# A change to a kernel

A Trainium2 kernel in raw Bass. Each change is traced through the code before it is run; then its result is given, and at the end why.

## The inputs

The reference program's inputs, by name, type and shape:

~~~text
L0_attn_x: float32 [2, 512, 512]
L0_attn_wq: float32 [512, 4096]
L0_attn_wk: float32 [512, 1024]
L0_attn_wv: float32 [512, 1024]
L0_attn_wo: float32 [4096, 512]
L0_ffn_gate_w: int32 [512, 1792]
L0_ffn_gate_z: int32 [4, 1792]
L0_ffn_gate_s: float32 [4, 1792]
L0_ffn_up_w: int32 [512, 1792]
L0_ffn_up_z: int32 [4, 1792]
L0_ffn_up_s: float32 [4, 1792]
L0_ffn_down_w: int32 [1792, 512]
L0_ffn_down_z: int32 [14, 512]
L0_ffn_down_s: float32 [14, 512]
~~~

## The kernel

This version passes the check below.

~~~python
from contextlib import ExitStack
import numpy as np
import concourse.bass as bass
from concourse import mybir
F32 = mybir.dt.float32
F32R = mybir.dt.float32r
I32 = mybir.dt.int32
ALU = mybir.AluOpType
ACT = mybir.ActivationFunctionType
P = 128
BATCH, SEQ, HID = 2, 512, 512
TOK = BATCH * SEQ
KT = HID // P
TT = TOK // P
QB = SEQ // P
NKV, GQ = 8, 4
INTER = 1792
NI = INTER // P
PAIRS = NI // 2
EPS = 1e-5
MASKED = -3.0e38
def wait(eng, sem, count):
    if isinstance(count, int) and count <= 0:
        return
    eng.wait_ge(sem, count)
def three_passes(pe, out, stat, mov, first, last):
    pe.matmul(out, stat[1], mov[0], start=first, stop=False)
    pe.matmul(out, stat[0], mov[1], start=False, stop=False)
    return pe.matmul(out, stat[0], mov[0], start=False, stop=last)
class Shared:
    WORK = 11
    ROPE_AT = 9
    RING, DQ = 3, 2
    def __init__(self, nc, ctx):
        sb = lambda name, shape, dt=F32: ctx.enter_context(nc.sbuf_tensor(name, shape, dt))
        sem = lambda name: ctx.enter_context(nc.semaphore(name))
        self.ident = sb("ident_sb", [P, P])
        self.xt_hi = sb("xt_hi", [P, KT, TOK], F32R)
        self.xt_lo = sb("xt_lo", [P, KT, TOK], F32R)
        self.y = sb("y", [P, TT, HID])
        self.work = sb("work", [P, self.WORK, 512])
        self.w_hi = sb("w_hi", [P, 6, KT, P], F32R)
        self.w_lo = sb("w_lo", [P, 6, KT, P], F32R)
        self.tables = sb("tables", [P, 2, SEQ])
        self.kept = sb("kept", [P, 2, GQ * P])
        self.ps = ctx.enter_context(nc.psum_tensor("ps", [P, 8, 512], F32))
        self.raw_in = [sem(f"ffn_raw_in{s}") for s in range(self.RING)]
        self.zero_off = sem("zero_off")
        self.scaled = sem("scaled")
        self.w_hi_done = sem("ffn_w_hi_done")
        self.w_split = sem("ffn_w_split")
        self.gu_ready = sem("gu_ready")
        self.silu_done = sem("silu_done")
        self.mid_done = sem("mid_done")
        self.y_ready = sem("y_ready")
    def raw(self, s):
        w, z, sc = (self.work[:, 3 * s + i, :] for i in range(3))
        return w.bitcast(I32), z.bitcast(I32), sc
    def dq(self, q):
        return self.work[:, 3 * self.RING + q, :]
    def gate_up(self, pe, e, kind, ks=range(KT)):
        ii, hf = ORDER[e]
        s, cols = FfnWeights.slot_of(kind, ii), slice(hf * 512, (hf + 1) * 512)
        for k in ks:
            last = three_passes(pe, self.ps[:, 2 * (e % 2) + kind, :], (self.w_hi[:, s, k, :], self.w_lo[:, s, k, :]),
                                (self.xt_hi[:, k, cols], self.xt_lo[:, k, cols]), k == 0, k == KT - 1)
        if ks[-1] == KT - 1:
            last.then_inc(self.gu_ready, 1)
    def silu(self, act, n, e):
        act.wait_ge(self.gu_ready, n * 8 + (2 * e + 1))
        wait(act, self.mid_done, n * 4 + (e - 1))
        act.activation(self.tables[:, e % 2, :], self.ps[:, 2 * (e % 2) + GATE, :], ACT.Silu).then_inc(self.silu_done, 1)
    def middle(self, dve, n, e):
        dve.wait_ge(self.gu_ready, n * 8 + (2 * e + 2))
        dve.wait_ge(self.silu_done, n * 4 + (e + 1))
        dve.tensor_tensor(self.kept[:, e % 2, :], self.tables[:, e % 2, :], self.ps[:, 2 * (e % 2) + UP, :],
                          ALU.mult).then_inc(self.mid_done, 1)
GATE, UP, DOWN = 0, 1, 2
ORDER = [(0, 0), (0, 1), (1, 0), (1, 1)]
FIRST = [(GATE, 0), (UP, 0)]
IN_BODY = [(GATE, 1, 0), (UP, 1, 0), (DOWN, 0, 0), (GATE, 0, 1), (UP, 0, 1), (DOWN, 1, 0)]
IN_LAST = [(GATE, 1, 0), (UP, 1, 0), (DOWN, 0, 0), (DOWN, 1, 0)]
BESIDE = [(0,), (1,), (2, 3), (4, 5)]
BESIDE_LAST = [(0,), (1,), (2,), (3,)]
EARLY = 3
EARLY_LOADS = 5
EARLY_PRODUCTS = 2
EARLY_MIDDLES = 2
ZEROED = 4
class FfnWeights:
    def __init__(self, sh, weights):
        self.sh, self.weights = sh, weights
    @staticmethod
    def slot_of(kind, ii):
        return 4 + ii if kind == DOWN else 2 * ii + kind
    @staticmethod
    def index(n, at):
        return n * 6 + (2 + at)
    @staticmethod
    def piece(at):
        return FIRST[at + 2] if at < 0 else IN_BODY[at][:2]
    @staticmethod
    def ring_slot(at):
        return (2 + at) % Shared.RING
    def load(self, eng, n, at, kind, ii, pair):
        sh, s = self.sh, self.ring_slot(at)
        gate_w, gate_z, gate_s, up_w, up_z, up_s, down_w, down_z, down_s = self.weights
        to_w, to_z, to_s = sh.raw(s)
        wait(eng, sh.w_split, self.index(n, at) - sh.RING + 1)
        cols = bass.ds(pair * (2 * P) + ii * P, P)
        if kind == DOWN:
            row = bass.ds(pair * 2 + ii, 1)
            spread = lambda t: t[row, :].rearrange("a c -> (a c)").partition_broadcast(P)
            eng.dma_start(to_w, down_w[cols, :]).then_inc(sh.raw_in[s], 16)
            eng.dma_start(to_z, spread(down_z)).then_inc(sh.raw_in[s], 16)
            eng.dma_start(to_s, spread(down_s)).then_inc(sh.raw_in[s], 16)
        else:
            w, z, sc = (gate_w, gate_z, gate_s) if kind == GATE else (up_w, up_z, up_s)
            cut = lambda t: t.rearrange("p (k c) -> p k c", k=KT)
            eng.dma_start(cut(to_w), w[:, cols].rearrange("(k p) c -> p k c", p=P)).then_inc(sh.raw_in[s], 16)
            eng.dma_start(cut(to_z), z[:, cols].partition_broadcast(P)).then_inc(sh.raw_in[s], 16)
            eng.dma_start(cut(to_s), sc[:, cols].partition_broadcast(P)).then_inc(sh.raw_in[s], 16)
    def dequantise(self, dve, n, at):
        sh, s, q = self.sh, self.ring_slot(at), at % Shared.DQ
        k = self.index(n, at)
        w, z, sc = sh.raw(s)
        dve.wait_ge(sh.raw_in[s], (n * 2 + ((2 + at) // sh.RING + 1)) * 48)
        wait(dve, sh.w_split, k - sh.DQ + 1)
        dve.tensor_tensor(sh.dq(q), w, z, ALU.subtract).then_inc(sh.zero_off, 1)
        dve.wait_ge(sh.zero_off, k + 1)
        dve.tensor_tensor(sh.dq(q), sh.dq(q), sc, ALU.mult).then_inc(sh.scaled, 1)
    def target(self, kind, ii):
        flat = lambda w: w[:, self.slot_of(kind, ii), :, :].rearrange("p k c -> p (k c)")
        return flat(self.sh.w_hi), flat(self.sh.w_lo)
    def hi(self, act, n, at, kind, ii):
        act.wait_ge(self.sh.scaled, self.index(n, at) + 1)
        act.activation(self.target(kind, ii)[0], self.sh.dq(at % Shared.DQ), ACT.Copy).then_inc(self.sh.w_hi_done, 1)
    def lo(self, pool, n, at, kind, ii):
        hi, lo = self.target(kind, ii)
        pool.wait_ge(self.sh.w_hi_done, self.index(n, at) + 1)
        pool.tensor_tensor(lo, self.sh.dq(at % Shared.DQ), hi.bitcast(F32), ALU.subtract).then_inc(self.sh.w_split, 1)
def ffn_block(nc, sh, fw, x, out):
    gu_ready = sh.gu_ready
    with ExitStack() as ctx:
        sb = lambda name, shape, dt=F32: ctx.enter_context(nc.sbuf_tensor(name, shape, dt))
        sem = lambda name: ctx.enter_context(nc.semaphore(name))
        mid = sh.kept
        mid_hi = sb("mid_hi", [P, 2, TOK], F32R)
        mid_lo = sb("mid_lo", [P, 2, TOK], F32R)
        acc = sb("ffn_acc", [P, TT, HID])
        res = sb("res", [P, TT, HID])
        ps = sh.ps
        ps_down = ps[:, 4:8, :]
        gate_of = lambda t: ps[:, t % 4, :]
        silu_done, mid_done = sh.silu_done, sh.mid_done
        mid_hi_done = sem("mid_hi_done")
        mid_split = sem("mid_split")
        down_ready = sem("down_ready")
        acc_done = sem("acc_done")
        res_in = sem("res_in")
        gate_done = sem("gate_done")
        gated = sem("gated")
        last_joined = sem("last_joined")
        joined = sem("joined")
        stored = sem("stored")
        block = ctx.enter_context(nc.Block())
        def pieces(n, last, e):
            if last:
                return [(at, *IN_LAST[at]) for at in BESIDE_LAST[e]]
            return [(at, *IN_BODY[at]) for at in BESIDE[e] if not (first(n) and at < EARLY)]
        def first(n):
            return isinstance(n, int) and n == 0
        def over_pairs(eng, body):
            body(0, False)
            with eng.Fori(1, PAIRS - 1) as n:
                body(n, False)
            body(PAIRS - 1, True)
        @block.sync
        def _(sp):
            def body(n, last):
                for e in range(4):
                    for at, kind, ii, ahead in pieces(n, last, e):
                        if first(n) and at < EARLY_LOADS:
                            continue
                        fw.load(sp, n, at, kind, ii, n + ahead if ahead else n)
            over_pairs(sp, body)
            sp.dma_start(res[:, :, :], x.rearrange("(t p) h -> p t h", p=P)).then_inc(res_in, 16)
            for t in range(TT):
                if t < TT - 1:
                    sp.wait_ge(joined, t + 1)
                else:
                    sp.wait_ge(last_joined, 1)
                sp.dma_start(out[t * P:(t + 1) * P, :], res[:, t, :]).then_inc(stored, 16)
            sp.wait_ge(stored, 16 * TT)
        @block.tensor
        def _(pe):
            def gate_up(n, e):
                ii = ORDER[e][0]
                for kind in (GATE, UP):
                    wait(pe, sh.w_split, (fw.index(n, kind) if ii else fw.index(n, kind - 3)) + 1)
                    if kind == GATE:
                        wait(pe, silu_done, n * 4 + (e - 1))
                    else:
                        wait(pe, mid_done, n * 4 + (e - 1))
                    sh.gate_up(pe, e, kind)
            def down(after, t, last=False):
                pe.wait_ge(mid_split, after * 4 + (-1 if t < TT // 2 else 0))
                pe.wait_ge(sh.w_split, fw.index(after, -3 if last else -1) + 1)
                pe.wait_ge(acc_done, after * TT + (ZEROED - TT + t - 4 + 1))
                for ii in range(2):
                    done = three_passes(pe, ps_down[:, t % 4, :],
                                        (mid_hi[:, ii, t * P:(t + 1) * P], mid_lo[:, ii, t * P:(t + 1) * P]),
                                        fw.target(DOWN, ii), ii == 0, ii == 1)
                done.then_inc(down_ready, 1)
            def body(n, last):
                for e in range(EARLY_PRODUCTS if first(n) else 0, 4):
                    gate_up(n, e)
                    if e < 2:
                        for t in range(4 * e, 4 * e + 4):
                            down(n, t)
            over_pairs(pe, body)
            for t in range(TT):
                down(PAIRS, t, True)
        @block.scalar
        def _(act):
            def hi_of_mid(n, e):
                ii, hf = ORDER[e]
                act.wait_ge(mid_done, n * 4 + (e + 1))
                if e < 2 and not first(n):
                    act.wait_ge(down_ready, n * TT - (TT - 4 * (e + 1)))
                act.activation(mid_hi[:, ii, hf * 512:(hf + 1) * 512], mid[:, e % 2, :], ACT.Copy).then_inc(mid_hi_done, 1)
            def body(n, last):
                for e in range(4):
                    split = pieces(n, last, e)
                    for at, kind, ii, _ahead in split[:1]:
                        fw.hi(act, n, at, kind, ii)
                    if not first(n) or e >= EARLY_MIDDLES:
                        sh.silu(act, n, e)
                    for at, kind, ii, _ahead in split[1:]:
                        fw.hi(act, n, at, kind, ii)
                    hi_of_mid(n, e)
            over_pairs(act, body)
            for t in range(TT):
                act.wait_ge(acc_done, ZEROED + TT * (PAIRS - 1) + t + 1)
                wait(act, gated, t - 3)
                act.activation(gate_of(t), acc[:, t, :], ACT.Silu).then_inc(gate_done, 1)
        @block.gpsimd
        def _(pool):
            def split_mid(n, e):
                ii, hf = ORDER[e]
                pool.wait_ge(mid_hi_done, n * 4 + (e + 1))
                cols = slice(hf * 512, (hf + 1) * 512)
                pool.tensor_tensor(mid_lo[:, ii, cols], mid[:, e % 2, :], mid_hi[:, ii, cols].bitcast(F32),
                                   ALU.subtract).then_inc(mid_split, 1)
            def body(n, last):
                for e in range(4):
                    for at, kind, ii, _ahead in pieces(n, last, e):
                        fw.lo(pool, n, at, kind, ii)
                    split_mid(n, e)
            for t in range(0, TT, TT // ZEROED):
                pool.memset(acc[:, t:t + TT // ZEROED, :], 0.0).then_inc(acc_done, 1)
            over_pairs(pool, body)
            for t in range(TT - 1):
                if t == 0:
                    pool.wait_ge(res_in, 16)
                pool.wait_ge(gated, t + 1)
                pool.tensor_tensor(res[:, t, :], acc[:, t, :], res[:, t, :], ALU.add).then_inc(joined, 1)
        @block.vector
        def _(dve):
            def accumulate(after, t):
                dve.wait_ge(down_ready, after * TT + (t + 1 - TT))
                dve.tensor_tensor(acc[:, t, :], ps_down[:, t % 4, :], acc[:, t, :], ALU.add).then_inc(acc_done, 1)
            def gate(t):
                dve.wait_ge(gate_done, t + 1)
                dve.tensor_tensor(acc[:, t, :], gate_of(t), sh.y[:, t, :], ALU.mult).then_inc(gated, 1)
            def body(n, last):
                for e in range(4):
                    for at, _kind, _ii, _ahead in pieces(n, last, e):
                        fw.dequantise(dve, n, at)
                    if not first(n) or e >= EARLY_MIDDLES:
                        wait(dve, mid_split, n * 4 + (e - 1))
                        sh.middle(dve, n, e)
                    if e < 2 and not first(n):
                        for t in range(4 * e, 4 * e + 4):
                            accumulate(n, t)
                if first(n):
                    dve.wait_ge(acc_done, ZEROED)
            dve.wait_ge(sh.y_ready, NKV * TT)
            dve.tensor_tensor(sh.y[:, TT - 1, :], ps[:, 7, :], sh.y[:, TT - 1, :], ALU.add)
            over_pairs(dve, body)
            for t in range(TT):
                accumulate(PAIRS, t)
                if t >= 1:
                    gate(t - 1)
            gate(TT - 1)
            dve.wait_ge(res_in, 16)
            dve.wait_ge(gated, TT)
            dve.tensor_tensor(res[:, TT - 1, :], acc[:, TT - 1, :], res[:, TT - 1, :], ALU.add).then_inc(last_joined, 1)
def attention_block(nc, sh, fw, x, wq, wk, wv, wo, cos_in, sin_in, causal_in, keep_in, ident_in):
    K_, Q_, V_, WO_ = 0, 1, 5, 6
    NPIECE = 10
    RING = 5
    UNITS = NKV * BATCH
    ident, xt_hi, xt_lo, y, w_hi, w_lo = sh.ident, sh.xt_hi, sh.xt_lo, sh.y, sh.w_hi, sh.w_lo
    raw = [sh.work[:, s, :] for s in range(RING)]
    roped = sh.work[:, Shared.ROPE_AT:Shared.ROPE_AT + 2, :]
    roped_first = [sh.work[:, Shared.ROPE_AT + row, :] for row in (0, 1, -4, -3)]
    direct = sh.work[:, Shared.ROPE_AT - 2:Shared.ROPE_AT, :]
    xin = y
    PROJ = 7
    TURN = 6
    with ExitStack() as ctx:
        sb = lambda name, shape, dt=F32: ctx.enter_context(nc.sbuf_tensor(name, shape, dt))
        sem = lambda name: ctx.enter_context(nc.semaphore(name))
        q_hi = sb("q_hi", [P, 2, GQ, SEQ], F32R)
        q_lo = sb("q_lo", [P, 2, GQ, SEQ], F32R)
        v_t = sb("v_t", [P, SEQ])
        v_hi = sb("v_hi", [P, 2, QB, P], F32R)
        v_lo = sb("v_lo", [P, 2, QB, P], F32R)
        probs = sb("probs", [P, GQ, P])
        o_hi = sb("o_hi", [P, 2, GQ, P], F32R)
        o_lo = sb("o_lo", [P, 2, GQ, P], F32R)
        k_hi = sb("k_hi", [P, 2, SEQ], F32R)
        k_lo = sb("k_lo", [P, 2, SEQ], F32R)
        pt_hi = sb("pt_hi", [P, 2, GQ * P], F32R)
        pt_lo = sb("pt_lo", [P, 2, GQ * P], F32R)
        wo_hi = sb("wo_hi", [P, 2 * GQ * HID], F32R)
        wo_lo = sb("wo_lo", [P, 2 * GQ * HID], F32R)
        cos, sin = sh.tables[:, 0, :], sh.tables[:, 1, :]
        kept = sh.kept
        causal = sb("causal_sb", [P, P])
        keep = sb("keep_sb", [P, 2, P])
        neg_max = sb("neg_max", [P, GQ])
        total = sb("total", [P, GQ])
        waited = sb("waited", [P, 1])
        preload = sb("preload", [P, 2])
        inv = sb("inv", [P, GQ])
        stats = sb("stats", [P, TT, 6])
        mv = sb("mv", [P, TT, 2])
        var, root, r0, r2, corr, rstd = (sb(name, [P, TT]) for name in ("var", "root", "r0", "r2", "corr", "rstd"))
        ps = sh.ps
        ps_proj = ps[:, 0:3, :]
        ps_pt = ps[:, 3, :]
        ps_score = ps[:, 4:6, :].rearrange("p a (h w c) -> p (a h) w c", h=2, w=2)
        ps_o = ps[:, 6, :]
        ps_y = ps[:, 7, :]
        x_in = [sem(f"x_in{t}") for t in range(TT)]
        ident_ld = sem("ident_ld")
        stat_done = sem("stat_done")
        var_done = sem("var_done")
        root_done = sem("root_done")
        newton = sem("newton")
        xn_done = sem("xn_done")
        turned = sem("turned")
        xt_hi_done = sem("xt_hi_done")
        xt_done = sem("xt_done")
        centred = sem("centred")
        rope_sum = sem("rope_sum")
        y_zeroed = sem("y_zeroed")
        table_in = sem("table_in")
        raw_in = [sem(f"att_raw_in{s}") for s in range(RING)]
        w_hi_done = sem("w_hi_done")
        w_split = sem("w_split")
        proj_ready = sem("proj_ready")
        proj_drained = sem("proj_drained")
        v_hi_done = sem("v_hi_done")
        sin_done = sem("sin_done")
        cos_done = sem("cos_done")
        rope_hi = sem("rope_hi")
        rope_split = sem("rope_split")
        scores_ready = sem("scores_ready")
        folded = sem("folded")
        max_done = sem("max_done")
        exp_done = sem("exp_done")
        inv_done = sem("inv_done")
        probs_ready = sem("probs_ready")
        pt_ready = sem("pt_ready")
        kept_done = sem("kept_done")
        pt_hi_done = sem("pt_hi_done")
        pt_split = sem("pt_split")
        o_ready = sem("o_ready")
        o_hi_done = sem("o_hi_done")
        o_split = sem("o_split")
        y_ready = sh.y_ready
        y_added = sem("y_added")
        block = ctx.enter_context(nc.Block())
        def over_heads(eng, body):
            body(0, False)
            with eng.Fori(1, NKV - 1) as g:
                body(g, False)
            body(NKV - 1, True)
        def windows(j):
            return range(0 if j else 1, 2)
        def parts(unit, j):
            return unit * (2 * QB - 1) + (2 * j - 1 if j else 0)
        def load_weight(eng, g, p):
            s = p % RING
            wait(eng, w_split, g * NPIECE + (p - RING + 1))
            if p >= WO_:
                src = wo[bass.ds(g * (GQ * P) + (p - WO_) * P, P), :]
                dst = raw[s][:, :]
            else:
                w, col = (wk, g * P) if p == K_ else (wv, g * P) if p == V_ else (wq, g * (GQ * P) + (p - Q_) * P)
                src = w[:, bass.ds(col, P)].rearrange("(k p) c -> p k c", p=P)
                dst = raw[s][:, :].rearrange("p (k c) -> p k c", k=KT)
            eng.dma_start(dst, src).then_inc(raw_in[s], 16)
        def split_target(g, p):
            if p < WO_:
                flat = lambda w: w[:, p, :, :].rearrange("p k c -> p (k c)")
                return flat(w_hi), flat(w_lo)
            half = (g & 1) * (GQ * HID)
            at = bass.ds(half + (p - WO_) * HID, HID)
            return wo_hi[:, at], wo_lo[:, at]
        def weight_hi(act, g, p):
            act.wait_ge(raw_in[p % RING], g * 32 + (p // RING + 1) * 16)
            act.activation(split_target(g, p)[0], raw[p % RING][:, :], ACT.Copy).then_inc(w_hi_done, 1)
        def weight_lo(pool, g, p):
            pool.wait_ge(w_hi_done, g * NPIECE + (p + 1))
            hi, lo = split_target(g, p)
            pool.tensor_tensor(lo, raw[p % RING][:, :], hi.bitcast(F32), ALU.subtract).then_inc(w_split, 1)
        SPLIT_AT = {(0, 0): (0,), (0, 1): (1,), (0, 2): (2,), (0, 3): (3, 4), (1, 0): (5,), (1, 1): (6,),
                    (1, 2): (7, 8), (1, 3): (9,)}
        FFN_AT = {(0, 3): (-2,), (1, 0): (-1,), (1, 1): (0,), (1, 2): (1,), (1, 3): (2,)}
        def row_of(unit, b, i):
            return roped_first[i % 4] if isinstance(unit, int) and unit == 0 else roped[:, (5 * b + i) % 2, :]
        def before(g, b, j):
            return ((2, 3, 5) if first_unit(g, b) else (1, 3, 5))[j]
        def after(g, b, j):
            return ((None, 4, None) if first_unit(g, b) else (2, 4, None))[j]
        def left(g, b, j):
            return ((1, None, 4) if first_unit(g, b) else (None, 2, 4))[j]
        def first_unit(g, b):
            return isinstance(g, int) and (g, b) == (0, 0)
        BANK = ((0, 1, 2, 0, 1, 2, 0), (1, 2, 0, 1, 2, 0, 1))
        FREE = ((-1, 0, -2), (-2, -1, 0))
        bank = lambda b, k: ps_proj[:, BANK[b][k], :]
        GROUP = TT // 2
        @block.sync
        def _(sp):
            def load_x(tiles):
                for t in tiles:
                    sp.dma_start(xin[:, t, :], x[t * P:(t + 1) * P, :]).then_inc(x_in[t], 16)
            load_x(range(0, GROUP, 2))
            for p in range(2):
                load_weight(sp, 0, p)
            load_x(range(GROUP, TT, 2))
            sp.dma_start(cos[:, :], cos_in).then_inc(table_in, 16)
            sp.dma_start(sin[:, :], sin_in).then_inc(table_in, 16)
            sp.dma_start(causal[:, :], causal_in).then_inc(table_in, 16)
            sp.dma_start(keep[:, :, :], keep_in).then_inc(table_in, 16)
            for p in range(2, NPIECE):
                load_weight(sp, 0, p)
            def body(g, last):
                if not last:
                    for p in range(NPIECE):
                        load_weight(sp, g + 1, p)
            over_heads(sp, body)
            sp.wait_ge(w_split, NKV * NPIECE)
            for at in range(-2, 0):
                fw.load(sp, 0, at, *FIRST[at + 2], 0)
            for at, (kind, ii, pair) in enumerate(IN_BODY[:EARLY_LOADS]):
                fw.load(sp, 0, at, kind, ii, pair)
        @block.tensor
        def _(pe):
            def project(g, unit, b, k):
                wait(pe, w_split, g * NPIECE + (k + 1))
                wait(pe, proj_drained, unit * PROJ + (k - 2 if k >= 3 else FREE[b][k]))
                for t in range(KT):
                    cols = slice(b * SEQ, (b + 1) * SEQ)
                    last = three_passes(pe, bank(b, k), (w_hi[:, k, t, :], w_lo[:, k, t, :]),
                                        (xt_hi[:, t, cols], xt_lo[:, t, cols]), t == 0, t == KT - 1)
                last.then_inc(proj_ready, 1)
            def turn_v(unit, b):
                pe.wait_ge(proj_drained, unit * PROJ + TURN)
                for t in range(QB):
                    last = pe.transpose(bank(b, TURN)[:, t * P:(t + 1) * P], v_t[:, t * P:(t + 1) * P], ident[:, :])
                last.then_inc(proj_ready, 1)
            def scores(n, unit, b, j, heads=range(GQ)):
                wait(pe, exp_done, n * GQ)
                w0 = windows(j)[0]
                for h in heads:
                    wait(pe, rope_split, unit * 5 + (h + 2))
                    q = [t[:, b, h, j * P:(j + 1) * P] for t in (q_hi, q_lo)]
                    k = [t[:, b, (j - 1 + w0) * P:(j + 1) * P] for t in (k_hi, k_lo)]
                    last = three_passes(pe, ps_score[:, h, w0:2, :].rearrange("p w c -> p (w c)"), q, k, True, True)
                    if h == GQ - 1:
                        last.then_inc(scores_ready, 1)
            def turn_probs(n):
                for h in range(GQ):
                    pe.wait_ge(probs_ready, n * GQ + (h + 1))
                    last = pe.transpose(ps_pt[:, h * P:(h + 1) * P], probs[:, h, :], ident[:, :])
                last.then_inc(pt_ready, 1)
            def weigh_values(n, unit, b, j):
                pe.wait_ge(proj_drained, unit * PROJ + PROJ)
                wait(pe, o_split, n)
                for i, w in enumerate(windows(j)):
                    pe.wait_ge(pt_split, parts(unit, j) + (i + 1))
                    v = [t[:, b, j - 1 + w, :] for t in (v_hi, v_lo)]
                    last = three_passes(pe, ps_o[:, :], v, (pt_hi[:, w, :], pt_lo[:, w, :]), i == 0, w == 1)
                last.then_inc(o_ready, 1)
            def project_out(g, b, j):
                if (b, j) == (0, 0):
                    if isinstance(g, int) and g == 0:
                        return
                    owner = g + 1
                else:
                    owner = g
                    wait(pe, w_split, g * NPIECE + NPIECE)
                n = g * 8 + (4 * b + j)
                pe.wait_ge(o_split, n)
                wait(pe, y_added, n - 1)
                par = (j - 1) % 2
                for h in range(GQ):
                    last = three_passes(pe, ps_y[:, :], (o_hi[:, par, h, :], o_lo[:, par, h, :]),
                                        split_target(owner, WO_ + h), h == 0, h == GQ - 1)
                last.then_inc(y_ready, 1)
            def turn_x(group):
                for t in range(group * GROUP, (group + 1) * GROUP):
                    pe.wait_ge(xn_done, t + 1)
                    for k in range(KT):
                        last = pe.transpose(ps[:, t, k * P:(k + 1) * P], xin[:, t, k * P:(k + 1) * P], ident[:, :])
                    last.then_inc(turned, 1)
            def ffn_product(e, kind, ks=range(KT)):
                if ks[0] == 0:
                    pe.wait_ge(sh.w_split, fw.index(0, kind if ORDER[e][0] else kind - 2) + 1)
                    if (e, kind) == (0, GATE):
                        pe.wait_ge(proj_drained, UNITS * PROJ)
                    if (e, kind) == (1, UP):
                        pe.wait_ge(kept_done, UNITS * (2 * QB - 1))
                sh.gate_up(pe, e, kind, ks)
            def project_first():
                cols, out = slice(0, SEQ), bank(0, K_)
                pe.wait_ge(xt_hi_done, GROUP)
                pe.wait_ge(xt_done, 1)
                pe.wait_ge(w_hi_done, 1)
                for t in range(KT):
                    pe.matmul(out, w_hi[:, K_, t, :], xt_hi[:, t, cols], start=t == 0, stop=False)
                pe.wait_ge(w_split, 1)
                for t in range(KT):
                    pe.matmul(out, w_lo[:, K_, t, :], xt_hi[:, t, cols], start=False, stop=False)
                pe.wait_ge(xt_done, GROUP)
                for t in range(KT):
                    last = pe.matmul(out, w_hi[:, K_, t, :], xt_lo[:, t, cols], start=False, stop=t == KT - 1)
                last.then_inc(proj_ready, 1)
            pe.wait_ge(ident_ld, 16)
            turn_x(0)
            project_first()
            for k in range(1, TURN):
                if k == V_:
                    turn_x(1)
                project(0, 0, 0, k)
            turn_v(0, 0)
            pe.wait_ge(xt_done, TT)
            scores(0, 0, 0, 0)
            project(0, 1, 1, 0)
            project(0, 1, 1, 1)
            def body(g, last):
                for b in range(2):
                    unit = g * 2 + b
                    ahead = not (last and b == 1)
                    gn, un, bn = (g, g * 2 + 1, 1) if b == 0 else (g + 1, g * 2 + 2, 0)
                    for j in range(QB):
                        n = g * 8 + (4 * b + j)
                        turn_probs(n)
                        if ahead and j == QB - 1:
                            turn_v(un, bn)
                        if j < QB - 1:
                            scores(n + 1, unit, b, j + 1)
                        elif ahead:
                            scores(n + 1, un, bn, 0)
                        if ahead and j < QB - 1:
                            project(gn, un, bn, before(g, b, j))
                        elif not last:
                            project(g + 1, unit + 2, b, 0)
                        elif not ahead and j < QB - 2:
                            ffn_product(0, (GATE, UP)[j])
                        elif not ahead:
                            ffn_product(1, GATE, range(2) if j < QB - 1 else range(2, KT))
                        project_out(g, b, j)
                        if not ahead and j == QB - 1:
                            ffn_product(1, UP, range(2))
                        weigh_values(n, unit, b, j)
                        if not ahead and j == QB - 1:
                            ffn_product(1, UP, range(2, KT))
                        if ahead and j < QB - 1 and after(g, b, j):
                            project(gn, un, bn, after(g, b, j))
            over_heads(pe, body)
            project_out(NKV - 1, 1, QB)
        @block.scalar
        def _(act):
            def rope_target(b, i):
                return (k_hi[:, b, :], k_lo[:, b, :]) if i == 0 else (q_hi[:, b, i - 1, :], q_lo[:, b, i - 1, :])
            def hi_of_roped(unit, b, i):
                if isinstance(unit, int) and unit == 0:
                    act.wait_ge(rope_sum, i + 1)
                else:
                    act.wait_ge(proj_drained, unit * PROJ + (i + 1))
                act.activation(rope_target(b, i)[0], row_of(unit, b, i), ACT.Copy).then_inc(rope_hi, 1)
            def hi_of_v(unit, b):
                act.wait_ge(proj_ready, unit * PROJ + PROJ)
                act.activation(v_hi[:, b, :, :], bank(b, TURN).rearrange("p (t c) -> p t c", t=QB),
                               ACT.Copy).then_inc(v_hi_done, 1)
            def exps(n):
                act.wait_ge(max_done, n + 1)
                for h in range(GQ):
                    act.activation(probs[:, h, :], ps_score[:, h, 1, :], ACT.Exp, bias=neg_max[:, h:h + 1],
                                   accum_out=total[:, h:h + 1]).then_inc(exp_done, 1)
            def normalise(n):
                act.wait_ge(inv_done, n + 1)
                for h in range(GQ):
                    act.activation(probs[:, h, :], probs[:, h, :], ACT.Copy, scale=inv[:, h:h + 1]).then_inc(probs_ready, 1)
            def hi_of_probs(unit, j):
                for i, w in enumerate(windows(j)):
                    act.wait_ge(kept_done, parts(unit, j) + (i + 1))
                    act.activation(pt_hi[:, w, :], kept[:, w, :], ACT.Copy).then_inc(pt_hi_done, 1)
            def hi_of_o(n, j):
                act.wait_ge(o_ready, n + 1)
                act.activation(o_hi[:, j % 2, :, :], ps_o.rearrange("p (h c) -> p h c", h=GQ), ACT.Copy).then_inc(o_hi_done, 1)
            def root_of_var(group):
                cols = slice(group * GROUP, (group + 1) * GROUP)
                act.wait_ge(var_done, TT // 2 * (group + 1) + group + 1)
                act.activation(root[:, cols], var[:, cols], ACT.Sqrt).then_inc(root_done, 1)
            def hi_of_x(group):
                for t in range(group * GROUP, (group + 1) * GROUP):
                    act.wait_ge(turned, t + 1)
                    act.activation(xt_hi[:, :, t * P:(t + 1) * P],
                                   ps[:, t, :].rearrange("p (k c) -> p k c", k=KT), ACT.Copy).then_inc(xt_hi_done, 1)
            for t in range(1, TT, 2):
                act.dma_start(xin[:, t, :], x[t * P:(t + 1) * P, :]).then_inc(x_in[t], 16)
                if t == GROUP - 1:
                    act.dma_start(ident[:, :], ident_in).then_inc(ident_ld, 16)
            def centre(group):
                for t in range(group * GROUP, (group + 1) * GROUP):
                    act.activation(xin[:, t, :], xin[:, t, :], ACT.Identity, scale=-1.0, bias=mv[:, t, 0:1]).then_inc(centred, 1)
            def scale(group):
                act.wait_ge(newton, 5 * (group + 1))
                for t in range(group * GROUP, (group + 1) * GROUP):
                    act.wait_ge(centred, t - group * GROUP + 1)
                    act.activation(xin[:, t, :], xin[:, t, :], ACT.Copy, scale=rstd[:, t:t + 1]).then_inc(xn_done, 1)
            root_of_var(0)
            for p in range(2):
                weight_hi(act, 0, p)
            hi_of_x(0)
            for p in range(2, 6):
                weight_hi(act, 0, p)
            root_of_var(1)
            centre(1)
            hi_of_roped(0, 0, 0)
            scale(1)
            act.wait_ge(root_done, 2)
            act.activation(preload[:, 0:1], root[:, 0:1], ACT.Exp)
            hi_of_roped(0, 0, 1)
            hi_of_roped(0, 0, 2)
            hi_of_x(1)
            hi_of_roped(0, 0, 3)
            hi_of_roped(0, 0, 4)
            act.wait_ge(proj_ready, V_ + 1)
            act.activation(v_t[:, :], bank(0, V_), ACT.Copy).then_inc(proj_drained, 1)
            hi_of_v(0, 0)
            exps(0)
            normalise(0)
            for p in range(6, 8):
                weight_hi(act, 0, p)
            hi_of_roped(1, 1, 0)
            for p in range(8, 10):
                weight_hi(act, 0, p)
            def body(g, last):
                for b in range(2):
                    ahead = not (last and b == 1)
                    unit = g * 2 + b
                    un, bn = (g * 2 + 1, 1) if b == 0 else (g * 2 + 2, 0)
                    for j in range(QB):
                        n = g * 8 + (4 * b + j)
                        more = ahead or j < QB - 1
                        hi_of_probs(unit, j)
                        if more:
                            exps(n + 1)
                        if ahead and j < QB - 1 and left(g, b, j):
                            hi_of_roped(un, bn, left(g, b, j))
                        if ahead and j == QB - 1:
                            hi_of_v(un, bn)
                        if more:
                            normalise(n + 1)
                        if ahead and j < 2:
                            hi_of_roped(un, bn, before(g, b, j))
                        if not last and j == QB - 1:
                            hi_of_roped(unit + 2, b, 0)
                        if last:
                            for at in FFN_AT.get((b, j), ()):
                                fw.hi(act, 0, at, *fw.piece(at))
                        hi_of_o(n, j)
                        if not last:
                            for p in SPLIT_AT[b, j]:
                                if p < WO_:
                                    act.wait_ge(proj_ready, (g * 2 + 1) * PROJ + (p + 1))
                                else:
                                    wait(act, y_ready, g * 8)
                                weight_hi(act, g + 1, p)
            over_heads(act, body)
            act.wait_ge(proj_drained, UNITS * PROJ)
            for e in range(EARLY_MIDDLES):
                sh.silu(act, 0, e)
        @block.gpsimd
        def _(pool):
            def lo_of_roped(unit, b, i):
                pool.wait_ge(rope_hi, unit * 5 + (i + 1))
                hi, lo = (k_hi[:, b, :], k_lo[:, b, :]) if i == 0 else (q_hi[:, b, i - 1, :], q_lo[:, b, i - 1, :])
                pool.tensor_tensor(lo, row_of(unit, b, i), hi.bitcast(F32), ALU.subtract).then_inc(rope_split, 1)
            def lo_of_probs(unit, j):
                for i, w in enumerate(windows(j)):
                    pool.wait_ge(pt_hi_done, parts(unit, j) + (i + 1))
                    pool.tensor_tensor(pt_lo[:, w, :], kept[:, w, :], pt_hi[:, w, :].bitcast(F32),
                                       ALU.subtract).then_inc(pt_split, 1)
            def sum_of_roped(i):
                pool.wait_ge(sin_done, 2 * i + 2)
                pool.wait_ge(proj_drained, i + 1)
                pool.tensor_tensor(roped_first[i % 4], roped_first[i % 4], direct[:, i % 2, :], ALU.add).then_inc(rope_sum, 1)
            pool.wait_ge(xn_done, GROUP)
            for p in range(6):
                weight_lo(pool, 0, p)
            sum_of_roped(0)
            sum_of_roped(1)
            for i in range(5):
                lo_of_roped(0, 0, i)
                if i + 2 < 5:
                    sum_of_roped(i + 2)
            pool.wait_ge(turned, TT)
            pool.memset(y[:, TT - 1, :], 0.0).then_inc(y_zeroed, 1)
            for p in range(WO_, WO_ + 2):
                weight_lo(pool, 0, p)
            lo_of_roped(1, 1, 0)
            for p in range(WO_ + 2, NPIECE):
                weight_lo(pool, 0, p)
            def body(g, last):
                for b in range(2):
                    ahead = not (last and b == 1)
                    unit = g * 2 + b
                    un, bn = (g * 2 + 1, 1) if b == 0 else (g * 2 + 2, 0)
                    for j in range(QB):
                        lo_of_probs(unit, j)
                        if ahead and j < QB - 1 and left(g, b, j):
                            lo_of_roped(un, bn, left(g, b, j))
                        if ahead and j < 2:
                            lo_of_roped(un, bn, before(g, b, j))
                        if not last and j == QB - 1:
                            lo_of_roped(unit + 2, b, 0)
                        if last:
                            for at in FFN_AT.get((b, j), ()):
                                fw.lo(pool, 0, at, *fw.piece(at))
                        if not last:
                            for p in SPLIT_AT[b, j]:
                                weight_lo(pool, g + 1, p)
            over_heads(pool, body)
        @block.vector
        def _(dve):
            def statistics(tiles):
                for t in tiles:
                    dve.wait_ge(x_in[t], 16)
                    dve.bn_stats(stats[:, t, :], xin[:, t, :]).then_inc(stat_done, 1)
                for t in tiles:
                    dve.wait_ge(stat_done, t + 1)
                    dve.bn_aggr(mv[:, t, :], stats[:, t, :]).then_inc(var_done, 1)
            def variance(group):
                c = slice(group * GROUP, (group + 1) * GROUP)
                dve.wait_ge(var_done, GROUP * (group + 1) + group)
                dve.tensor_scalar(var[:, c], mv[:, c, 1], EPS, None, ALU.add).then_inc(var_done, 1)
            def normed(group):
                c = slice(group * GROUP, (group + 1) * GROUP)
                done = 5 * group
                dve.wait_ge(root_done, group + 1)
                dve.reciprocal(r0[:, c], root[:, c]).then_inc(newton, 1)
                dve.wait_ge(newton, done + 1)
                dve.tensor_tensor(r2[:, c], r0[:, c], r0[:, c], ALU.mult).then_inc(newton, 1)
                dve.wait_ge(newton, done + 2)
                dve.tensor_tensor(corr[:, c], r2[:, c], var[:, c], ALU.mult).then_inc(newton, 1)
                dve.wait_ge(newton, done + 3)
                a, k = (-0.5, 1.5) if group == 0 else (0.5, -1.5)
                dve.tensor_scalar(r2[:, c], corr[:, c], a, k, ALU.mult, ALU.add).then_inc(newton, 1)
                dve.wait_ge(newton, done + 4)
                dve.tensor_tensor(rstd[:, c], r0[:, c], r2[:, c], ALU.mult).then_inc(newton, 1)
                if group:
                    return
                dve.wait_ge(newton, done + 5)
                for t in range(group * GROUP, (group + 1) * GROUP):
                    dve.tensor_scalar(xin[:, t, :], xin[:, t, :], mv[:, t, 0:1], rstd[:, t:t + 1],
                                      ALU.subtract, ALU.mult).then_inc(xn_done, 1)
            def lo_of_x(group):
                for t in range(group * GROUP, (group + 1) * GROUP):
                    dve.wait_ge(xt_hi_done, t + 1)
                    dve.tensor_tensor(xt_lo[:, :, t * P:(t + 1) * P], ps[:, t, :].rearrange("p (k c) -> p k c", k=KT),
                                      xt_hi[:, :, t * P:(t + 1) * P].bitcast(F32), ALU.subtract).then_inc(xt_done, 1)
            def drain_v(unit, b):
                dve.wait_ge(proj_ready, unit * PROJ + (V_ + 1))
                dve.tensor_copy(v_t[:, :], bank(b, V_)).then_inc(proj_drained, 1)
            def lo_of_v(unit, b):
                dve.wait_ge(v_hi_done, unit + 1)
                dve.tensor_tensor(v_lo[:, b, :, :], bank(b, TURN).rearrange("p (t c) -> p t c", t=QB),
                                  v_hi[:, b, :, :].bitcast(F32), ALU.subtract).then_inc(proj_drained, 1)
            def rope_first(i):
                half, at = P // 2, bank(0, i)
                dve.wait_ge(proj_ready, i + 1)
                wait(dve, rope_split, i - 3)
                dve.tensor_tensor(roped_first[i % 4][0:half, :], at[half:P, :], sin[half:P, :], ALU.mult).then_inc(sin_done, 1)
                dve.tensor_tensor(roped_first[i % 4][half:P, :], at[0:half, :], sin[0:half, :], ALU.mult).then_inc(sin_done, 1)
                wait(dve, rope_sum, i - 1)
                dve.tensor_tensor(direct[:, i % 2, :], at, cos[:, :], ALU.mult).then_inc(proj_drained, 1)
            def rope(unit, b, i):
                par, half, at = (5 * b + i) % 2, P // 2, bank(b, i)
                dve.wait_ge(proj_ready, unit * PROJ + (i + 1))
                wait(dve, rope_split, unit * 5 + (i - 1))
                dve.tensor_tensor(roped[0:half, par, :], at[half:P, :], sin[half:P, :], ALU.mult).then_inc(sin_done, 1)
                dve.tensor_tensor(roped[half:P, par, :], at[0:half, :], sin[0:half, :], ALU.mult).then_inc(sin_done, 1)
                dve.wait_ge(sin_done, unit * 10 + (2 * i + 2))
                dve.tensor_tensor(at, at, cos[:, :], ALU.mult).then_inc(cos_done, 1)
                dve.wait_ge(cos_done, unit * 5 + (i - 4))
                dve.tensor_tensor(roped[:, par, :], at, roped[:, par, :], ALU.add).then_inc(proj_drained, 1)
            def fold_and_max(n, j):
                dve.wait_ge(scores_ready, n + 1)
                dve.memset(waited[:, :], 0.0)
                own = ps_score[:, :, 1, :]
                over_h = lambda m: m.unsqueeze(1).broadcast_to([P, GQ, P])
                if j:
                    dve.copy_predicated(own, over_h(causal[:, :]).bitcast(I32), ps_score[:, :, 0, :]).then_inc(folded, 1)
                else:
                    dve.tensor_tensor(own, own, over_h(causal[:, :]), ALU.add).then_inc(folded, 1)
                dve.wait_ge(folded, n + 1)
                dve.tensor_reduce(neg_max[:, :], own, mybir.AxisListType.X, ALU.max, negate=True).then_inc(max_done, 1)
            def invert(n):
                dve.wait_ge(exp_done, n * GQ + GQ)
                dve.reciprocal(inv[:, :], total[:, :]).then_inc(inv_done, 1)
            def unfold(n, unit, j):
                dve.wait_ge(pt_ready, n + 1)
                for w in windows(j):
                    dve.tensor_tensor(kept[:, w, :].rearrange("p (h c) -> p h c", h=GQ),
                                      ps_pt.rearrange("p (h c) -> p h c", h=GQ),
                                      keep[:, w, :].unsqueeze(1).broadcast_to([P, GQ, P]), ALU.mult).then_inc(kept_done, 1)
            def lo_of_o(n, j):
                dve.wait_ge(o_hi_done, n + 1)
                dve.tensor_tensor(o_lo[:, j % 2, :, :], ps_o.rearrange("p (h c) -> p h c", h=GQ),
                                  o_hi[:, j % 2, :, :].bitcast(F32), ALU.subtract).then_inc(o_split, 1)
            def add_y(g, b, j):
                if isinstance(g, int) and (g, b, j) == (0, 0, 0):
                    return
                tile = (4 * b + j - 1) % TT
                if isinstance(g, int) and (g, b, j) == (0, 0, 1):
                    dve.wait_ge(y_zeroed, 1)
                dve.wait_ge(y_ready, g * 8 + (4 * b + j))
                if isinstance(g, int) and g == 0 and tile < TT - 1:
                    dve.tensor_copy(y[:, tile, :], ps_y).then_inc(y_added, 1)
                else:
                    dve.tensor_tensor(y[:, tile, :], ps_y, y[:, tile, :], ALU.add).then_inc(y_added, 1)
            statistics(range(0, GROUP))
            variance(0)
            normed(0)
            lo_of_x(0)
            statistics(range(GROUP, TT))
            variance(1)
            dve.wait_ge(table_in, 64)
            rope_first(0)
            normed(1)
            for i in range(1, 5):
                rope_first(i)
            lo_of_x(1)
            lo_of_v(0, 0)
            fold_and_max(0, 0)
            invert(0)
            rope(1, 1, 0)
            def body(g, last):
                for b in range(2):
                    ahead = not (last and b == 1)
                    unit = g * 2 + b
                    un, bn = (g * 2 + 1, 1) if b == 0 else (g * 2 + 2, 0)
                    for j in range(QB):
                        n = g * 8 + (4 * b + j)
                        more = ahead or j < QB - 1
                        unfold(n, unit, j)
                        if more:
                            fold_and_max(n + 1, (j + 1) % QB)
                        if ahead and j < QB - 1 and left(g, b, j):
                            rope(un, bn, left(g, b, j))
                        if ahead and j == QB - 1:
                            lo_of_v(un, bn)
                        if more:
                            invert(n + 1)
                        if ahead and j < 2:
                            rope(un, bn, before(g, b, j))
                        if ahead and j == 2:
                            drain_v(un, bn)
                        if not last and j == QB - 1:
                            rope(unit + 2, b, 0)
                        if last:
                            for at in FFN_AT.get((b, j), ()):
                                dve.wait_ge(rope_split, UNITS * 5)
                                fw.dequantise(dve, 0, at)
                        add_y(g, b, j)
                        lo_of_o(n, j)
            over_heads(dve, body)
            dve.wait_ge(pt_split, UNITS * (2 * QB - 1))
            for e in range(EARLY_MIDDLES):
                sh.middle(dve, 0, e)
def build(nc, a, out):
    with ExitStack() as ctx:
        sh = Shared(nc, ctx)
        x = a["L0_attn_x"].rearrange("b s h -> (b s) h")
        fw = FfnWeights(sh, [a[f"L0_ffn_{m}_{v}"] for m in ("gate", "up", "down") for v in "wzs"])
        attention_block(nc, sh, fw, x, a["L0_attn_wq"], a["L0_attn_wk"], a["L0_attn_wv"], a["L0_attn_wo"],
                        a["rope_cos"], a["rope_sin"], a["causal"], a["keep"], a["ident"])
        ffn_block(nc, sh, fw, x, out.rearrange("b s h -> (b s) h"))
def shape_constants():
    half = P // 2
    inv_freq = (np.float32(10000.0) ** (-np.arange(half, dtype=np.float32) / np.float32(half))).astype(np.float32)
    angle = inv_freq[:, None] * np.arange(SEQ, dtype=np.float32)[None, :]
    scale = float(P) ** -0.25
    cos, sin = np.cos(angle) * np.float32(scale), np.sin(angle) * np.float32(scale)
    q, c = np.arange(P)[:, None], np.arange(P)[None, :]
    own = q <= c
    return {
        "ident": np.eye(P, dtype=np.float32),
        "rope_cos": np.concatenate([cos, cos]),
        "rope_sin": np.concatenate([sin, -sin]),
        "causal": np.where(c > q, np.float32(MASKED), np.float32(0.0)).astype(np.float32),
        "keep": np.stack([~own, own], axis=1).astype(np.float32),
    }
def kernel(**inputs):
    import concourse.bacc as bacc
    from concourse.bass_utils import run_bass_kernel_spmd
    nc = bacc.Bacc("TRN2", target_bir_lowering=False, num_devices=1)
    arrays = {name: np.ascontiguousarray(a) for name, a in inputs.items()}
    arrays.update(shape_constants())
    aps = {name: nc.dram_tensor(name, a.shape, mybir.dt.from_np(a.dtype), kind="ExternalInput").ap()
           for name, a in arrays.items()}
    out = nc.dram_tensor("out", (BATCH, SEQ, HID), F32, kind="ExternalOutput").ap()
    build(nc, aps, out)
    r = run_bass_kernel_spmd(nc, [arrays], core_ids=[0])
    return r.results[0]["out"]
~~~

## The check

Each version is built for the chip and then run in the instruction-level simulator with its race detector on. The run must end, and the outputs must be finite and agree with the reference within bounds. A version can fail by a data race, a semaphore race, a deadlock, NaN or inf, wrong values, a read of memory that it has not written, or a refusal by the build. The simulator fills memory that was never written with NaN and refuses most reads of bytes that still belong to an earlier tile.

## Change 1, to the kernel above

~~~diff
--- before.py
+++ after.py
@@ -338,6 +338,8 @@
         stats = sb("stats", [P, TT, 6])
         mv = sb("mv", [P, TT, 2])
         var, root, r0, r2, corr, rstd = (sb(name, [P, TT]) for name in ("var", "root", "r0", "r2", "corr", "rstd"))
+        idle = q_hi[:, 1, 0, :]
+        IDLE_PRODUCTS = 24
         ps = sh.ps
         ps_proj = ps[:, 0:3, :]
         ps_pt = ps[:, 3, :]
@@ -380,6 +382,7 @@
         pt_split = sem("pt_split")
         o_ready = sem("o_ready")
         o_hi_done = sem("o_hi_done")
+        idle_in = sem("idle_in")
         o_split = sem("o_split")
         y_ready = sh.y_ready
         y_added = sem("y_added")
@@ -542,6 +545,9 @@
                 for t in range(KT):
                     last = pe.matmul(out, w_hi[:, K_, t, :], xt_lo[:, t, cols], start=False, stop=t == KT - 1)
                 last.then_inc(proj_ready, 1)
+            pe.wait_ge(idle_in, 1)
+            for _i in range(IDLE_PRODUCTS):
+                pe.matmul(ps[:, TT - 1, :], idle[:, 0:P], idle, start=True, stop=True)
             pe.wait_ge(ident_ld, 16)
             turn_x(0)
             project_first()
@@ -662,8 +668,6 @@
             for p in range(6, 8):
                 weight_hi(act, 0, p)
             hi_of_roped(1, 1, 0)
-            for p in range(8, 10):
-                weight_hi(act, 0, p)
             def body(g, last):
                 for b in range(2):
                     ahead = not (last and b == 1)
@@ -673,6 +677,9 @@
                         n = g * 8 + (4 * b + j)
                         more = ahead or j < QB - 1
                         hi_of_probs(unit, j)
+                        if first_unit(g, b) and j == 0:
+                            for p in range(8, 10):
+                                weight_hi(act, 0, p)
                         if more:
                             exps(n + 1)
                         if ahead and j < QB - 1 and left(g, b, j):
@@ -728,9 +735,6 @@
             pool.memset(y[:, TT - 1, :], 0.0).then_inc(y_zeroed, 1)
             for p in range(WO_, WO_ + 2):
                 weight_lo(pool, 0, p)
-            lo_of_roped(1, 1, 0)
-            for p in range(WO_ + 2, NPIECE):
-                weight_lo(pool, 0, p)
             def body(g, last):
                 for b in range(2):
                     ahead = not (last and b == 1)
@@ -738,6 +742,10 @@
                     un, bn = (g * 2 + 1, 1) if b == 0 else (g * 2 + 2, 0)
                     for j in range(QB):
                         lo_of_probs(unit, j)
+                        if first_unit(g, b) and j == 0:
+                            lo_of_roped(1, 1, 0)
+                            for p in range(WO_ + 2, NPIECE):
+                                weight_lo(pool, 0, p)
                         if ahead and j < QB - 1 and left(g, b, j):
                             lo_of_roped(un, bn, left(g, b, j))
                         if ahead and j < 2:
@@ -849,6 +857,7 @@
                     dve.tensor_copy(y[:, tile, :], ps_y).then_inc(y_added, 1)
                 else:
                     dve.tensor_tensor(y[:, tile, :], ps_y, y[:, tile, :], ALU.add).then_inc(y_added, 1)
+            dve.memset(idle, 1.0).then_inc(idle_in, 1)
             statistics(range(0, GROUP))
             variance(0)
             normed(0)
~~~

### Trace

1. The diff, hunk by hunk.
- `idle = q_hi[:, 1, 0, :]`, `IDLE_PRODUCTS = 24`: a [128, 512] F32R alias inside `q_hi`, no new space.
- `idle_in = sem("idle_in")`: one more semaphore.
- PE: wait `idle_in` 1, then 24 matmuls into `ps[:, TT - 1, :]`, bank 7, before `ident_ld`.
- ACT: `weight_hi(act, 0, 8..9)` leaves the prologue.
- ACT body: the same two calls after `hi_of_probs` for g=0, b=0, j=0.
- Pool: `lo_of_roped(1, 1, 0)` and `weight_lo(pool, 0, 8..9)` leave the prologue.
- Pool body: they return after `lo_of_probs(0, 0)`.
- DVE: `dve.memset(idle, 1.0).then_inc(idle_in, 1)` first on the queue.

2. Operands of the matmuls. The stationary is `idle[:, 0:P]`, [128, 128]; the moving is [128, 512]; both are F32R in SBUF. The output is 512 fp32, exactly one 2 KiB bank, as the Trainium skill's PSUM page requires. Each has `start=True, stop=True`, so each overwrites and no stale bits matter. Twenty-four ones-products give 128.0 everywhere, finite.

3. Is `idle` written before it is read? The only early writer is the DVE memset, whose own completion raises `idle_in` to 1; PE waits for 1. The memset covers all 128 partitions and 512 columns. DVE waits on nothing before it, so PE cannot stick here. One increment, one wait: no ambiguity. Is a memset with an F32R output legal? The fill is a 4-byte SBUF write and 1.0 has no bits to round away. The Trainium skill does not say whether an F32R memset has an encoding limit, so a small build risk stays open.

4. Who next overwrites `q_hi[:, 1, 0, :]`? `rope_target(1, 1)` is `q_hi[:, 1, 0, :]`, written by ACT in `hi_of_roped(1, 1, 1)`, at `left` = 1 in body g=0, j=0. It waits `proj_drained` 7+2 = 9. That count comes from DVE `rope(1, 1, 1)`, which waits `proj_ready` 7+2 = 9, incremented by PE's `project(0, 1, 1, 1)`, far behind the idle matmuls. The TensorE page says matmuls start and complete in program order, so the idle reads are finished. The memset precedes them through `idle_in`. Both hazards are ordered by those counts.

5. Who touches bank 7? The idle writes come first; `turn_x(1)` writes `ps[:, 7, :]` at t = 7, also on PE. DVE and ACT read bank 7 only after `turned` 8, and `ps_y` comes later still. No other engine is in bank 7 while the idle products run, so no collision. The final contents of bank 7 before use are the transposes'.

6. ACT run by hand. Before the body: `exps(0)`, `normalise(0)`, `weight_hi` 6 and 7 (`w_hi_done` 8), `hi_of_roped(1, 1, 0)` (`rope_hi` 6). In j=0: `hi_of_probs(0, 0)` waits `kept_done` 1, then pieces 8 and 9 raise `w_hi_done` to 9 and 10. Later in the same j, `SPLIT_AT[0, 0]` does piece 0 of g=1, reaching 11. The order of increments is unchanged: 8, 9, 10, 11. `first_unit(g, b)` holds only for integer g = 0, so a Fori trip emits nothing extra and the last trip, g = 7, likewise.

7. Can `hi_of_probs(0, 0)` depend on what now stands behind it? `kept_done` 1 needs DVE `unfold(0)`, after `invert(0)` and `rope(1, 1, 0)`. That rope waits `proj_ready` 8 and `rope_split` 5-1 = 4. Pool's prologue still gives five rope splits. `proj_ready` 8 needs `project(0, 1, 1, 0)`, waiting `w_split` 1 and `proj_drained` 7-2 = 5. `unfold(0)` also needs `pt_ready` 1, so PE `turn_probs(0)` with `probs_ready` 4 from `normalise(0)`. PE gets there after `project(0, 1, 1, 1)`, with `proj_drained` 6, given by ACT's copy of V. None of these needs `w_split` 9 or `rope_split` 6.

8. Pool run by hand. The prologue ends at `w_split` 8 and `rope_split` 5. Body j=0: `lo_of_probs(0, 0)` waits `pt_hi_done` 1, given by ACT before its moved pieces. Then `lo_of_roped(1, 1, 0)` waits `rope_hi` 6, already given; then `weight_lo` 8 and 9 wait `w_hi_done` 9 and 10. Next comes `left` 1, waiting `rope_hi` 7, and `before` 2, waiting 8. The split order 6, 7, 8 matches ACT's rope order.

9. Does a consumer need `rope_split` 6 too early? DVE `rope(1, 1, 1)` waits 5. `rope(1, 1, 2)` waits 5+1 = 6, and sits after `invert(1)`, which needs `exps(1)`. On ACT, `exps(1)` follows pieces 8 and 9, which wait only `raw_in[3]` and `raw_in[4]` at 32; those loads wait `w_split` 4 and 5. PE `scores(1, 0, 0, 1)` waits at most `rope_split` 5. Pool's split 6 needs none of `exps(1)`. No cycle appears.

10. Could rows be overwritten while the moved read is pending? `lo_of_roped(1, 1, 0)` reads roped row 5 % 2 = 1, `work[10]`. `rope(1, 1, 1)` uses row 0, `work[9]`, formerly i=4's row, protected by `rope_split` 5. `rope(1, 1, 2)` reuses row 1 after `rope_split` 6, the moved split itself. Exactly the required read is waited for.

11. Raw slots: pieces 8 and 9 occupy `work[3]` and `work[4]`. SP reloads them for g=1 p=3 and 4 after `w_split` 10+(3-5+1) = 9 and 10. The SP wait covers the later reads. For g=1 p=0 the wait is 6, given in the prologue, so `SPLIT_AT[0, 0]` can run.

12. Consumers of WO pieces 8 and 9: `project_out(0, 0, 1)` waits `w_split` 10 at j=1. Pool reaches 10 after `w_hi_done` 10 in j=0; before this PE issues `weigh_values` for j=0, whose `pt_split` 1 Pool gives first, and the j=1 `turn_probs` and `scores(2)` need `probs_ready` and `exp_done` 8, which ACT gives without `w_split` 10. `scores` of unit 1 wait `rope_split` at least 7, covering `k_lo[:, 1, :]`. The chain advances.

13. Weighing. Riskiest new access is the idle read of bytes that become `q_hi` for b=1; `project(0, 1, 1, 1)` and its `last.then_inc(proj_ready, 1)` behind the idle products close it. The moved work keeps counter order and closes no circle. The remaining doubt is the builder's view of an F32R memset. A pass is expected.

Verdict before the run: it passes the check (chance of passing: 83 in 100).

### Result

The version was refused by the build.

~~~text
AssertionError: memset: ap has dtype dt.float32r, which MEMSET cannot write (the compiler back end fails NEFF generation with NCC_IXCG864, an ISA check); memset a float32 bitcast of the access pattern instead, ap.bitcast(dt.float32), which fills it with the constant's float32 bits (a float32r matmul truncates the low 12 mantissa bits of whatever the tile holds)
  line 942, in kernel: build(nc, aps, out)
  line 915, in build: attention_block(nc, sh, fw, x, a["L0_attn_wq"], a["L0_attn_wk"], a["L0_attn_wv"], a["L0_attn_wo"],
  line 762, in attention_block: @block.vector
  line 860, in _: dve.memset(idle, 1.0).then_inc(idle_in, 1)
~~~

## Trying a fix

Step 3 asked whether a memset with an F32R output is legal and left the doubt open. The message answers it: at line 860 `dve.memset(idle, 1.0)` has a dt.float32r output, since `idle` is a slice of `q_hi`, declared F32R. The write needs an F32 view; the matmuls keep F32R.

~~~diff
--- before.py
+++ after.py
@@ -858,5 +858,5 @@
                 else:
                     dve.tensor_tensor(y[:, tile, :], ps_y, y[:, tile, :], ALU.add).then_inc(y_added, 1)
-            dve.memset(idle, 1.0).then_inc(idle_in, 1)
+            dve.memset(idle.bitcast(F32), 1.0).then_inc(idle_in, 1)
             statistics(range(0, GROUP))
             variance(0)
~~~

The bitcast gives MEMSET a float32 output over the same [128, 512] bytes, so the named assertion cannot fire, and 1.0 has zero low mantissa bits for the F32R reads. No count or space changes. The remaining risk is a second fault hidden so far: the builder may ask that F32R matmul operands come from F32R writers, or the moved splits may race. The message itself recommends the bitcast, and the traced waits hold, so a pass is likely. Chance of passing: 85 in 100.

The patched version passed the check.

The run confirms that the float32 view removes the refusal and that no second fault stood behind it in the check; the patched version was not run on a chip. The patch cures the fault for the check: MEMSET now gets an output dtype it can write, over the same bytes. It adds no wait and gives up no part of the change. Declaring `idle` as an F32 view would need a cast back at both matmul operands to keep the products F32R, so the memset line is the smaller place.

## Why change 1 failed

The rule that decides the case comes from the builder's assertion: MEMSET cannot write a float32r output, and the value filled does not matter to it. A slice keeps the dtype of its tensor, so the alias carried F32R to the memset.

Before the change no memset had a float32r output. The others write `acc`, `waited` and the last tile of `y`, all made with the default `dt=F32`, and the F32R buffers were filled by `activation` or `tensor_tensor`. Building ended at the refused line, before any simulation.

On a chip. The build refuses this version, so no program exists and nothing reaches a chip.

The trace in hindsight. Step 3 asked whether such a memset is legal and answered from the value: "The fill is a 4-byte SBUF write and 1.0 has no bits to round away". Whether MEMSET may carry that output dtype is a separate question, and the step left it as "a small build risk", which step 13 carried into a pass.

The printed code gave a warning: an F32R memset was a new combination without precedent in the kernel. That hints at the restriction but does not state it.

The conclusion of the ordering steps, that the moved work closes no circle, agrees with the patched version's pass.

To carry over. When a change adds a memset, trace its output, through any slice or alias, back to the declared dtype: MEMSET cannot write float32r and needs a float32 bitcast of the access pattern.
